# A change to a kernel

A Trainium2 kernel in raw Bass. Each change is traced through the code before it is run; then its result is given, and at the end why.

## The inputs

The reference program's inputs, by name, type and shape:

~~~text
x: float32 [8, 128, 128]
ctx_1024: float32 [8, 120, 128]
L0_attn_Wqkv: float32 [384, 128]
L0_attn_Wg: float32 [16, 128]
L0_attn_bg: float32 [16]
L0_attn_Wb: float32 [16, 128]
L0_attn_bb: float32 [16]
L0_attn_Wout: float32 [128, 128]
L0_xattn_Wq: float32 [128, 128]
L0_xattn_bq: float32 [128]
L0_xattn_Wk: float32 [128, 128]
L0_xattn_bk: float32 [128]
L0_xattn_Wv: float32 [128, 128]
L0_xattn_bv: float32 [128]
L0_xattn_Wo: float32 [128, 128]
L0_xattn_bo: float32 [128]
L0_ffn_W1: float32 [128, 512]
L0_ffn_b1: float32 [512]
L0_ffn_quantum_phases: float32 [512]
L0_ffn_quantum_weights_real: float32 [512]
L0_ffn_quantum_weights_imag: float32 [512]
L0_ffn_W2: float32 [512, 128]
L0_ffn_b2: float32 [128]
L1_attn_W_in: float32 [128, 512]
L1_attn_b_in: float32 [512]
L1_attn_W_x: float32 [256, 32]
L1_attn_b_x: float32 [32]
L1_attn_W_dt: float32 [256, 256]
L1_attn_b_dt: float32 [256]
L1_attn_W_out: float32 [256, 128]
L1_attn_b_out: float32 [128]
L1_attn_A_log: float32 [256, 16]
L1_attn_D_param: float32 [256]
L1_xattn_gamma_media: float32 [128]
L1_xattn_beta_media: float32 [128]
L1_xattn_gamma_lat: float32 [128]
L1_xattn_beta_lat: float32 [128]
L1_xattn_Wq: float32 [128, 1024]
L1_xattn_bq: float32 [1024]
L1_xattn_Wkv: float32 [128, 2048]
L1_xattn_bkv: float32 [2048]
L1_xattn_Wo: float32 [1024, 128]
L1_xattn_bo: float32 [128]
L1_ffn_W_r: float32 [128, 128]
L1_ffn_W_k: float32 [128, 128]
L1_ffn_W_v: float32 [128, 128]
L1_ffn_mu_r: float32 [128]
L1_ffn_mu_k: float32 [128]
~~~

## The kernel

This version passes the check below. Parts that the changes do not touch are left out, as marked.

~~~python
from contextlib import ExitStack
import numpy as np
import concourse.bass as bass
from concourse import mybir
F32 = mybir.dt.float32
BF16 = mybir.dt.bfloat16
ALU = mybir.AluOpType
ACT = mybir.ActivationFunctionType
AX = mybir.AxisListType
P = 128
B, T, D = 8, 128, 128
BT = B * T
HB = B // 2
BANK = 512
H, DH = 16, 8
C = 8
NC = T // C
TC = 120
NM = TC // 16
NK = NM * 16
FF = 512
NF = FF // P
DI = 256
NH = DI // P
NS = 16
XH = 8
KV = TC + T
EPS = 1e-5
TWO_PI = float(2 * np.pi)
PI_F = float(np.nextafter(np.float32(np.pi), np.float32(0)))
ROUND = 1.5 * 2.0 ** 23
PACKS = {
# ... lines 33 to 42 left out
ROWS = ["bo0", "b2", "b_out", "bo1", "g_med", "be_med", "g_lat", "be_lat"]
def columns(pack):
    at, out = 0, {}
    for name, n in PACKS[pack]:
        out[name] = (at, n)
        at += n
    return out, at
def decoder(nc, first, x, early, context, fold, late, rows, out):
    with ExitStack() as ctx:
        sems = {}
        def S(name):
            if name not in sems:
                sems[name] = ctx.enter_context(nc.semaphore(name))
            return sems[name]
        def sb(name, shape, dt=F32):
            return ctx.enter_context(nc.sbuf_tensor(name, shape, dt))
# ... lines 59 to 64 left out
        def W(name):
            pack, at, w = where[name]
            return tiles[pack][:, at:at + w]
        row_in = sb("rows_in", [P, len(ROWS), D])
        pick = sb("pick_wide", [3 * 2 * NS, 2 * NS, P], BF16)
        ident = W("ident")
# ... lines 71 to 93 left out
        arena = sb("arena", [P, 27000])
        ps = ctx.enter_context(nc.psum_tensor("ps", [P, 8 * BANK], F32))
        NORMS = [1, 2, 3, 4, 7, 5, 6]
        PARTS = [(0, HB), (HB, B - 1), (B - 1, B)]
        def normed(n, k=B):
            return NORMS.index(n) * B + k
        def halves(n, g):
            return 2 * (n - 1) + g + 1 + (len(PARTS) - 2) * (n > 5)
        class Arena:
            def __init__(self):
                self.at = 0
            def __call__(self, n):
                self.at += n
                assert self.at <= arena.shape[1], self.at
                return arena[:, self.at - n:self.at]
        def bank(k, n=1):
            return ps[:, k * BANK:(k + n) * BANK]
        def rows_of(ap):
            return ap.rearrange("p (b c) -> p b c", b=B)
        A = Arena()
        qkvt = A(B * (3 * D + 2 * H)).rearrange("p (n b h) -> p n b h", b=B, h=H)
        square = A(2 * T * DH)
        end = A.at
        A.at = 0
        sub_t = A(NC * 2 * DH * C)
        A(NC * 2 * DH)
        done = A.at
        A.at = 0
        u_terms = A(2 * C * DH * (DH + 1)).rearrange("p (n t i j) -> p n t i j", n=2, t=C, i=DH)
        s_terms = A(2 * DH * DH * (C + 1)).rearrange("p (n i j t) -> p n i j t", n=2, i=DH, j=DH)
        assert A.at <= done
        A.at = done
        Kend = A(T * DH).rearrange("p (c t j) -> p c t j", t=C, j=DH)
        assert A.at <= end
        A.at = end
        norm2 = A(2 * T)
        inv = A(2 * T)
        K = A(T * DH).rearrange("p (t j) -> p t j", j=DH)
        Q = A(T * DH).rearrange("p (t j) -> p t j", j=DH)
        gates = A(2 * T)
        decay = A(T * C).rearrange("p (c t i) -> p c t i", t=C, i=C)
        bdecay = A(T * C).rearrange("p (c t i) -> p c t i", t=C, i=C)
        gcum = A(T).rearrange("p (c t) -> p c t", t=C)
        bgcum = A(T).rearrange("p (c t) -> p c t", t=C)
        low = A(T * C).rearrange("p (c t i) -> p c t i", t=C, i=C)
        att = A(T * C).rearrange("p (c t i) -> p c t i", t=C, i=C)
        X = A(T * 2 * DH).rearrange("p (c t n) -> p c t n", t=C, n=2 * DH)
        U = A(T * DH).rearrange("p (c t i) -> p c t i", t=C, i=DH)
        state = A(NC * DH * DH).rearrange("p (c i j) -> p c i j", i=DH, j=DH)
        Qg = A(T * DH).rearrange("p (c t j) -> p c t j", t=C, j=DH)
        NR = NC // 2
# ... lines 145 to 151 left out
        beta = gates[:, T:2 * T].rearrange("p (c t) -> p c t", t=C)
        prods = prod_o.rearrange("p (n j c t i) -> p n j c t i", n=2, j=DH, c=NR, t=C)
        prod_s, prod_a = prods[:, 0], prods[:, 1]
        A = Arena()
# ... lines 156 to 165 left out
        A = Arena()
# ... lines 167 to 184 left out
        A = Arena()
# ... lines 186 to 188 left out
        s5_z = A(2 * 512).rearrange("p (n i) -> p n i", n=2)
        s5_max = A(8).rearrange("p (n h) -> p n h", n=2)
        s5_den = A(8).rearrange("p (n h) -> p n h", n=2)
        s5_rden = A(8).rearrange("p (n h) -> p n h", n=2)
        xpad = A(B * (T + 1)).rearrange("p (b t) -> p b t", b=B)
        mixed = A(2 * BT).rearrange("p (n b t) -> p n b t", n=2, b=B)
        kact = A(BT)
        gate6 = A(BT)
        omm = A(2)
        block = ctx.enter_context(nc.Block())
        @block.sync
        def _(sp):
            soon = 3 * D + 2 * H + 2 + BT // 2
            sp.dma_start(tiles["first"][:, 0:soon], first[:, 0:soon]).then_inc(S("first_in"), 16)
            sp.dma_start(tiles["first"][:, soon:], first[:, soon:]).then_inc(S("second_in"), 16)
            sp.dma_start(xres[:], x).then_inc(S("x_in"), 16)
            sp.dma_start(tiles["early"][:], early).then_inc(S("early_in"), 16)
            sp.dma_start(kv_ctx[0:TC], context).then_inc(S("ctx_in"), 16)
            sp.dma_start(tiles["fold"][:], fold).then_inc(S("fold_in"), 16)
            sp.dma_start(row_in[:], rows.partition_broadcast(P)).then_inc(S("rows_in"), 16)
            sp.dma_start(tiles["late"][:], late).then_inc(S("late_in"), 16)
            for b, end in PARTS:
                sp.wait_ge(S("normed"), normed(6, end))
                sp.dma_start(out[b:end].rearrange("b t c -> t b c"), xrow[:, 0, b:end]).then_inc(S("stored"), 16)
            sp.wait_ge(S("stored"), len(PARTS) * 16)
        @block.vector
        def _(ve):
            count = [0]
            def step(ins):
                count[0] += 1
                ins.then_inc(S("vector_step"), 1)
            def join():
                ve.wait_ge(S("vector_step"), count[0])
            def then(ins):
                step(ins)
                join()
            tt, stt, ts = nc.vector.tensor_tensor, nc.vector.scalar_tensor_tensor, nc.vector.tensor_scalar
            def add_residual(n, g, acc):
                h = slice(g * HB, (g + 1) * HB)
                if n == 1:
                    ve.wait_ge(S("x_in"), 16)
                else:
                    ve.wait_ge(S("residual"), 2 * (n - 2) + g + 1)
                ve.wait_ge(S("projected"), (n - 1) * B + (g + 1) * HB)
                then(tt(xrow[:, n % 2, h], acc.rearrange("p (b c) -> p b c", b=HB), xres[:, h], ALU.add))
            def norms(halves):
                last = None
                for n, g, src, dst, make in halves:
                    if make is not None:
                        make()
                    batches = range(g * HB, (g + 1) * HB)
                    statistics(batches, src)
                    if last:
                        norm_finish(*last)
                    ts(veps[:, g * HB:(g + 1) * HB], mv[:, g * HB:(g + 1) * HB, 1], EPS, None, ALU.add).then_inc(S("var"), 1)
                    last = (n, g, batches, src, dst)
                norm_finish(*last)
            def stage_norms(n, k):
                return [(n, g, xrow[:, n % 2], xrow[:, n % 2], lambda g=g: add_residual(n, g, bank(k + g)))
                        for g in range(2)]
            def statistics(batches, src):
                for b in batches:
                    step(nc.vector.bn_stats(stats[:, b], src[:, b]))
                join()
                for b in batches:
                    step(nc.vector.bn_aggr(mv[:, b], stats[:, b]))
                join()
            def norm_finish(n, part, batches, src, dst):
                ve.wait_ge(S("rstd"), halves(n, part))
                for b in batches:
                    ts(dst[:, b], src[:, b], mv[:, b, 0:1], rstd[:, b:b + 1],
                       ALU.subtract, ALU.mult).then_inc(S("normed"), 1)
                ve.wait_ge(S("normed"), normed(n, batches[-1] + 1))
            for b in range(1, B, 2):
                ve.wait_ge(S("qkv_mm"), b + 1)
                nc.vector.tensor_copy(qkvt[:, :, b], bank(b)[:, 0:3 * D + 2 * H].rearrange("p (n h) -> p n h", h=H)).then_inc(S("qkv_odd"), 1)
            for n in range(2):
                ve.wait_ge(S("square"), n + 1)
                nc.vector.tensor_reduce(norm2[:, n * T:(n + 1) * T],
                                        square[:, n * T * DH:(n + 1) * T * DH].rearrange("p (t j) -> p t j", j=DH),
                                        AX.X, ALU.add).then_inc(S("square_sum"), 1)
            ve.wait_ge(S("square_sum"), 2)
            ts(norm2, norm2, 1e-24, None, ALU.max).then_inc(S("square_sum"), 1)
            ve.wait_ge(S("gates"), 2)
            ve.wait_ge(S("v_turned"), 1)
            step(tt(X[:, :, :, 0:DH], bank(4, 2).rearrange("p (j c t) -> p c t j", j=DH, t=C),
                    beta.unsqueeze(3).to_broadcast([P, NC, C, DH]), ALU.mult))
            ve.wait_ge(S("norm_root"), 1)
            then(nc.vector.reciprocal(inv, norm2))
            for n, dst in ((0, K), (1, Q)):
                tt(dst, bank(2 * n, 2).rearrange("p (j t) -> p t j", j=DH),
                   inv[:, n * T:(n + 1) * T].unsqueeze(2).to_broadcast([P, T, DH]), ALU.mult).then_inc(S("unit"), 1)
            ve.wait_ge(S("unit"), 2)
            Kc = K.rearrange("p (c t) j -> p c t j", t=C)
            at, rows_k = 0, []
            for t in range(1, C):
                n = NC * t * DH
                rows_k.append(gram_k[:, at:at + n].rearrange("p (c i j) -> p c i j", i=t, j=DH))
                at += n
                step(tt(rows_k[-1], Kc[:, :, t:t + 1, :].to_broadcast([P, NC, t, DH]), Kc[:, :, 0:t, :], ALU.mult))
            join()
            ve.wait_ge(S("cleared"), 4)
            for t in range(1, C):
                step(nc.vector.tensor_reduce(low[:, :, t, 0:t], rows_k[t - 1], AX.X, ALU.add))
            ve.wait_ge(S("decayed"), 4)
            join()
            then(tt(low, low, bdecay, ALU.mult))
            ve.wait_ge(S("w_start"), 1)
            for i in range(C - 1):
                left = C - 1 - i
                terms = sub_t[:, 0:NC * left * 2 * DH].rearrange("p (c t n) -> p c t n", c=NC, t=left)
                then(tt(terms, low[:, :, i + 1:, i:i + 1].to_broadcast([P, NC, left, 2 * DH]),
                        X[:, :, i:i + 1, :].to_broadcast([P, NC, left, 2 * DH]), ALU.mult))
                ins = tt(X[:, :, i + 1:, :], X[:, :, i + 1:, :], terms, ALU.subtract)
                if i < C - 2:
                    then(ins)
            ins.then_inc(S("solved"), 1)
            ve.wait_ge(S("solved"), 1)
            ve.wait_ge(S("state_zero"), 1)
            ve.wait_ge(S("k_end"), 1)
            need = [0, 0]
            def half_step(g, ins):
                step(ins)
                need[g] = count[0]
            def half_join(g):
                ve.wait_ge(S("vector_step"), need[g])
            rows_i = [slice(0, DH // 2), slice(DH // 2, DH)]
            HI = DH // 2
            for c in range(NC):
                ut, st = u_terms[:, c % 2], s_terms[:, c % 2]
                if c:
                    for g, h in enumerate(rows_i):
                        ve.wait_ge(S("state_ready"), 2 * (c - 1) + g + 1)
                        half_step(g, tt(ut[:, :, h, 0:DH], X[:, c, :, DH:].unsqueeze(2).to_broadcast([P, C, HI, DH]),
                                        state[:, c, h].unsqueeze(1).to_broadcast([P, C, HI, DH]), ALU.mult))
                    ve.wait_ge(S("u0_laid"), c)
                    for g, h in enumerate(rows_i):
                        half_join(g)
                        nc.vector.tensor_reduce(U[:, c, :, h], ut[:, :, h], AX.X, ALU.add).then_inc(S("u_ready"), 1)
                else:
                    nc.vector.tensor_copy(U[:, c], X[:, c, :, 0:DH]).then_inc(S("u_ready"), 2)
                if c + 1 < NC:
                    for g, h in enumerate(rows_i):
# ... lines 332 to 337 left out
                    for g, h in enumerate(rows_i):
                        half_join(g)
                        nc.vector.tensor_reduce(state[:, c + 1, h], st[:, h], AX.X, ALU.add).then_inc(S("state_ready"), 1)
            for n in range(2):
                ve.wait_ge(S("key0_mm"), n + 1)
                stt(key0[:, n * HB:(n + 1) * HB],
                    bank(n)[:, 0:HB * TC].rearrange("p (b t) -> p b t", b=HB)[:, :, 0:NK], W("bk0"),
                    W("mask_k").unsqueeze(1).to_broadcast([P, HB, NK]), ALU.add, ALU.mult).then_inc(S("key0"), 1)
            for n in range(2):
                ve.wait_ge(S("val0_mm"), n + 1)
                tt(val0[0:NK, n * HB:(n + 1) * HB], bank(2 + n)[0:NK].rearrange("p (b c) -> p b c", b=HB),
                   W("mask_v")[0:NK].unsqueeze(1).to_broadcast([NK, HB, D]), ALU.mult).then_inc(S("val0"), 1)
            ve.wait_ge(S("rows_in"), 16)
            ve.wait_ge(S("fold_bo_mm"), 1)
# ... lines 352 to 359 left out
            join()
            ts(cveps[0:TC], cmv[0:TC, :, 1], EPS, None, ALU.add).then_inc(S("ctx_var"), 1)
            ve.wait_ge(S("o_rows_mm"), 2 * 4)
            nc.vector.tensor_copy(ot.rearrange("p (n i) -> p i n", i=DH)[:, 4:],
                                  bank(1).rearrange("p (i n) -> p i n", i=4)).then_inc(S("o_rows_second"), 1)
            ve.wait_ge(S("o_cols_mm"), 2 * HB)
            nc.vector.tensor_copy(otT[:, 512:], bank(3)).then_inc(S("o_cols_second"), 1)
            norms(stage_norms(1, 4))
            def by_head(ap, g):
                return ap[:, g * HB:(g + 1) * HB].unsqueeze(2).to_broadcast([P, HB, NM, H])
            s2m, s2d, s2r = (ap.rearrange("p (b h) -> p b h", h=H) for ap in (s2_max, s2_den, s2_rden))
            s2e, s2p = (ap.rearrange("p (b m h) -> p b m h", b=B, h=H) for ap in (s2_e, s2_p))
            for g in range(2):
# ... lines 373 to 376 left out
                tt(s2e[:, h], sc.rearrange("p b (m h) -> p b m h", h=H), by_head(s2m, g),
                   ALU.subtract).then_inc(S("score0_shift"), 1)
            for g in range(2):
                h = slice(g * HB, (g + 1) * HB)
# ... lines 381 to 385 left out
            for b in range(B):
                ts(kv_ctx[0:TC, b], cr[0:TC, b], cmv[0:TC, b, 0:1], crstd[0:TC, b:b + 1],
                   ALU.subtract, ALU.mult).then_inc(S("ctx_norm"), 1)
            norms(stage_norms(2, 2))
            def turns_of(k):
                ve.wait_ge(S("angle"), 2 * (k + 1))
                if k >= 2:
                    ve.wait_ge(S("reduced"), k - 1)
                turns = s3_t[:, k % 2]
                then(ts(turns, s3_ang[:, k], 1 / TWO_PI, ROUND, ALU.mult, ALU.add))
                ts(turns, turns, ROUND, TWO_PI, ALU.subtract, ALU.mult).then_inc(S("turns"), 1)
            def clamp(k):
                ang = s3_ang[:, k]
                ve.wait_ge(S("reduced"), k + 1)
                ts(ang, ang, PI_F, -PI_F, ALU.min, ALU.max).then_inc(S("clamped"), 1)
            turns_of(0)
            turns_of(1)
# ... lines 403 to 417 left out
            for g in range(2):
# ... lines 419 to 424 left out
                then(tt(bc_r[0:32, h], bc_r[0:32, h], bc_mid[0:32, h], ALU.subtract))
                nc.vector.tensor_copy(bc_parts[64:96, h], bc_r[0:32, h]).then_inc(S("bc_parts"), 1)
            for n in range(NH):
                ve.wait_ge(S("dt_exp"), n + 1)
                then(ts(dtu[:, n], dt_e[:, n], 1.0, None, ALU.add))
                ts(dtu[:, n], dtu[:, n], 1.0, None, ALU.subtract).then_inc(S("exp_kept"), 1)
                if n == 0:
                    ve.wait_ge(S("exp_kept"), 1)
# ... lines 433 to 448 left out
            def drive_of(k):
                s, n = k // NH, k % NH
                ve.wait_ge(S("b_wide"), s + 1)
                if k >= 3:
                    ve.wait_ge(S("scan"), k - 2)
                tt(drive[:, k % 3], dtu[:, n], b_wide[:, s % 2], ALU.mult).then_inc(S("drive"), 1)
# ... lines 455 to 484 left out
            def shift(k):
                sim = bank(2 * (k % 2), 2).rearrange("p (h n) -> p h n", h=4)[:, :, 0:KV]
                ve.wait_ge(S("sim"), 4 * (k + 1))
                mx = s5_max[:, k % 2]
                then(nc.vector.tensor_reduce(mx, sim, AX.X, ALU.max))
                ts(mx, mx, -float(D) ** -0.5, None, ALU.mult).then_inc(S("sim_max"), 1)
            def add5(b):
                ve.wait_ge(S("y5_part"), 2 * (b + 1))
                if b == 0:
                    ve.wait_ge(S("residual"), 8)
                tt(xrow[:, 1, b], bank(7)[:, (b % 4) * D:(b % 4 + 1) * D], xres[:, b], ALU.add).then_inc(S("y5_out"), 1)
            def stat5(b):
                ve.wait_ge(S("y5_out"), b + 1)
                then(nc.vector.bn_stats(stats[:, b], xrow[:, 1, b]))
                then(nc.vector.bn_aggr(mv[:, b], stats[:, b]))
                for first, last in PARTS:
                    if b == last - 1:
                        ts(veps[:, first:last], mv[:, first:last, 1], EPS, None, ALU.add).then_inc(S("var"), 1)
            def finish5(part):
                norm_finish(5, part, range(*PARTS[part]), xrow[:, 1], xrow[:, 1])
            def mix(part):
                h = slice(*PARTS[part])
                ve.wait_ge(S("one_minus_mu"), 2)
                ve.wait_ge(S("xpad"), part + 2)
                for n in range(2):
                    step(ts(mixed[:, n, h], xpad[:, h, 0:T], omm[:, n:n + 1], None, ALU.mult))
                join()
                for n, mu in enumerate(("mu_k", "mu_r")):
                    stt(mixed[:, n, h], xpad[:, h, 1:], W(mu), mixed[:, n, h], ALU.mult, ALU.add).then_inc(S("mixed"), 1)
            def gated_residual(part):
                first, last = PARTS[part]
                h = slice(first * T, last * T)
                ve.wait_ge(S("recept"), part + 1)
                ve.wait_ge(S("kv_mm"), last)
                then(tt(gate6[:, h], gate6[:, h], bank(2 * part + 1)[:, 0:(last - first) * T], ALU.mult))
                then(tt(xrow[:, 0, first:last], xrow[:, 1, first:last],
                        gate6[:, h].rearrange("p (b c) -> p b c", c=D), ALU.add))
            shift(0)
            for k in range(2 * B):
                ve.wait_ge(S("exp5"), 4 * (k + 1))
                then(nc.vector.reciprocal(s5_rden[:, k % 2], s5_den[:, k % 2]))
                pr = s5_p[:, k % 2]
                tt(pr, pr, s5_rden[:, k % 2].unsqueeze(2).to_broadcast([P, 4, KV]), ALU.mult).then_inc(S("prob5"), 1)
                if k >= 4 and k % 2 == 0:
                    add5(k // 2 - 2)
# ... lines 530 to 538 left out
                if k >= 2:
                    ve.wait_ge(S("z5_mm"), k - 1)
                nc.vector.tensor_copy(s5_pT[:, k % 2, 1], bank(5)).then_inc(S("probT5_lat"), 1)
            stat5(B - 2)
            mix(0)
# ... lines 544 to 549 left out
            for part, (first, last) in enumerate(PARTS):
                gated_residual(part)
                statistics(range(first, last), xrow[:, 0])
                if part:
                    norm_finish(6, part - 1, range(*PARTS[part - 1]), xrow[:, 0], xrow[:, 0])
                ts(veps[:, first:last], mv[:, first:last, 1], EPS, None, ALU.add).then_inc(S("var"), 1)
            norm_finish(6, part, range(first, last), xrow[:, 0], xrow[:, 0])
        @block.gpsimd
        def _(po):
            count = [0]
            def step(ins):
                count[0] += 1
                ins.then_inc(S("pool_step"), 1)
            def join():
                po.wait_ge(S("pool_step"), count[0])
            def then(ins):
                step(ins)
                join()
            tt, ts = nc.gpsimd.tensor_tensor, nc.gpsimd.tensor_scalar
            nc.gpsimd.memset(low, 0.0).then_inc(S("cleared"), 1)
            nc.gpsimd.memset(att, 0.0).then_inc(S("cleared"), 1)
            nc.gpsimd.memset(mhalf[:], -0.5).then_inc(S("cleared"), 1)
# ... lines 572 to 587 left out
            then(tt(bgcum, gcum, beta, ALU.mult))
            ts(bgcum, bgcum, -1.0, None, ALU.mult).then_inc(S("decayed"), 1)
            tt(bdecay, decay, beta.unsqueeze(3).to_broadcast([P, NC, C, C]), ALU.mult).then_inc(S("decayed"), 1)
            po.wait_ge(S("decayed"), 4)
            po.wait_ge(S("unit"), 1)
            tt(X[:, :, :, DH:], K.rearrange("p (c t) j -> p c t j", t=C),
               bgcum.unsqueeze(3).to_broadcast([P, NC, C, DH]), ALU.mult).then_inc(S("w_start"), 1)
            po.wait_ge(S("unit"), 2)
            Kc = K.rearrange("p (c t) j -> p c t j", t=C)
            Qc = Q.rearrange("p (c t) j -> p c t j", t=C)
            at = 0
            for t in range(C):
                n = NC * (t + 1) * DH
                tt(gram_q[:, at:at + n].rearrange("p (c i j) -> p c i j", i=t + 1, j=DH),
                   Qc[:, :, t:t + 1, :].to_broadcast([P, NC, t + 1, DH]), Kc[:, :, 0:t + 1, :],
                   ALU.mult).then_inc(S("gram_q"), 1)
                at += n
            po.wait_ge(S("square_sum"), 3)
            tt(Kend, Kc, decay[:, :, C - 1, :].unsqueeze(3).to_broadcast([P, NC, C, DH]), ALU.mult).then_inc(S("k_end"), 1)
            step(tt(Qg, Qc, gcum.unsqueeze(3).to_broadcast([P, NC, C, DH]), ALU.mult))
            po.wait_ge(S("att_raw"), C)
            step(tt(att, att, decay, ALU.mult))
            join()
            po.wait_ge(S("unit"), 2)
            po.wait_ge(S("solved"), 1)
            for c in range(NC):
                if c:
                    po.wait_ge(S("state_ready"), 2 * c)
                if c >= NR:
                    po.wait_ge(S("o_mm"), c - NR + 1)
                tt(prod_s[:, :, c % NR].rearrange("p j t i -> p t i j"), Qg[:, c].unsqueeze(2).to_broadcast([P, C, DH, DH]),
                   state[:, c].unsqueeze(1).to_broadcast([P, C, DH, DH]), ALU.mult).then_inc(S("prods"), 1)
                po.wait_ge(S("u_ready"), 2 * (c + 1))
                tt(prod_a[:, :, c % NR].rearrange("p j t i -> p t i j"), att[:, c].unsqueeze(2).to_broadcast([P, C, DH, C]),
                   U[:, c].rearrange("p j i -> p i j").unsqueeze(1).to_broadcast([P, C, DH, C]),
                   ALU.mult).then_inc(S("prods"), 1)
            def power(n, g):
                h = slice(g * HB, (g + 1) * HB)
                po.wait_ge(S("var"), halves(n, g))
                tt(rstd[:, h], veps[:, h], mhalf[:, h], ALU.pow).then_inc(S("rstd"), 1)
            def residual(n, g, bias):
                h = slice(g * HB, (g + 1) * HB)
                po.wait_ge(S("normed"), normed(n - 1, (g + 1) * HB))
                tt(xres[:, h], xrow[:, (n - 1) % 2, h], bias.unsqueeze(1).to_broadcast([P, HB, D]),
                   ALU.add).then_inc(S("residual"), 1)
# ... lines 633 to 641 left out
            then(tt(s3_th, s3_th, s3_sin, ALU.subtract))
            ts(s3_th, s3_th, PI_F, -PI_F, ALU.min, ALU.max).then_inc(S("theta"), 1)
            po.wait_ge(S("theta"), 1)
            then(ts(s3_bias, W("b1"), 0.1, None, ALU.mult))
# ... lines 646 to 657 left out
            then(tt(s3_cf, s3_cf, W("w_im"), ALU.mult))
            ts(s3_cf, s3_cf, 0.1, None, ALU.mult).then_inc(S("gate_factor"), 1)
            power(2, 0)
            power(2, 1)
            def reduce_angle(k):
                po.wait_ge(S("turns"), k + 1)
                tt(s3_ang[:, k], s3_ang[:, k], s3_t[:, k % 2], ALU.subtract).then_inc(S("reduced"), 1)
            for g in range(2):
                residual(3, g, row_in[:, ROWS.index("b2")])
# ... lines 667 to 672 left out
            for n in range(NH):
                ts(diag_d[:, n], ident, W("d_skip")[:, n:n + 1], None, ALU.mult).then_inc(S("diag_d"), 1)
            po.wait_ge(S("normed"), normed(3))
            nc.gpsimd.memset(fade.rearrange("p n (b t) -> p (n b) t", t=T)[:, :, 0:1], 0.0).then_inc(S("fade_zero"), 1)
# ... lines 677 to 682 left out
            po.wait_ge(S("exp_kept"), 2)
            tt(dtu[:, 1], dt_e[:, 1], dtu[:, 1], ALU.subtract).then_inc(S("exp_lost"), 1)
            for k in range(NS * NH - 1):
                s = k // NH
# ... lines 687 to 715 left out
        def _(ac):
            act = nc.scalar.activation
            tables = [0]
            def table_of(function):
                if tables[0]:
                    ac.wait_ge(S("table"), tables[0])
                act(table[:], ident[:, 0:1], function).then_inc(S("table"), 1)
                tables[0] += 1
            def columns_out(n, g):
                ac.wait_ge(S("turned"), (n - 1) * B + HB * (g + 1))
                act(xcol[:, g * HB:(g + 1) * HB], bank(6 + g).rearrange("p (b t) -> p b t", b=HB),
                    ACT.Copy).then_inc(S("xcol"), 1)
            for b in range(0, B, 2):
                ac.wait_ge(S("qkv_mm"), b + 1)
                act(qkvt[:, :, b], bank(b)[:, 0:3 * D + 2 * H].rearrange("p (n h) -> p n h", h=H), ACT.Copy).then_inc(S("qkv_even"), 1)
            ac.wait_ge(S("gates_turned"), 1)
            for n, dst in enumerate((gates[:, 0:T], gates[:, T:])):
                act(dst, bank(6)[:, n * T:(n + 1) * T], ACT.Sigmoid, bias=W("gate_bias")[:, n:n + 1]).then_inc(S("gates"), 1)
            for n in range(2):
                ac.wait_ge(S("kq_turned"), n + 1)
                act(square[:, n * T * DH:(n + 1) * T * DH].rearrange("p (t j) -> p j t", j=DH),
                    bank(2 * n, 2).rearrange("p (j t) -> p j t", j=DH), ACT.Square).then_inc(S("square"), 1)
            ac.wait_ge(S("square_sum"), 3)
            act(norm2, norm2, ACT.Sqrt).then_inc(S("norm_root"), 1)
            for dst, sem, k in ((fold_qk, "fold_qk", 0), (fold_vo, "fold_vo", 2)):
                for g in range(2):
                    ac.wait_ge(S(sem + "_mm"), 4 * (g + 1))
                    act(dst[:, 4 * g:4 * g + 4], bank(k + g).rearrange("p (h c) -> p h c", h=4), ACT.Copy).then_inc(S(sem), 1)
            ac.wait_ge(S("fold_bq_mm"), 1)
            act(fold_bq[:], bank(4)[:, 0:XH], ACT.Copy).then_inc(S("fold_bq"), 1)
            ac.wait_ge(S("late_in"), 16)
            act(pick[:], W("pick")[0:96].unsqueeze(2).to_broadcast([96, 2 * NS, P]), ACT.Copy).then_inc(S("pick"), 1)
            ac.wait_ge(S("cleared"), 4)
            at = 0
# ... lines 750 to 754 left out
                at += NC * (t + 1)
            def outputs_out(g):
                ac.wait_ge(S("o_mm"), NR * (g + 1))
                act(osb.rearrange("p (i t) -> p i t", i=DH)[:, :, g * 64:(g + 1) * 64],
                    bank(6 + g).rearrange("p (t i) -> p i t", i=DH), ACT.Copy).then_inc(S("osb"), 1)
            ac.wait_ge(S("solved"), 1)
            for c in range(NC - 1):
                if c == NC - 2:
                    outputs_out(0)
                if c:
                    if c >= 3:
                        ac.wait_ge(S("u_ready"), 2 * (c - 1))
                    act(u_terms[:, c % 2, :, :, DH], X[:, c, :, 0:DH], ACT.Copy).then_inc(S("u0_laid"), 1)
                    ac.wait_ge(S("state_ready"), 2 * c)
                else:
                    ac.wait_ge(S("state_zero"), 1)
                act(s_terms[:, c % 2, :, :, C], state[:, c], ACT.Copy, scale=gcum[:, c, C - 1:C]).then_inc(S("s_laid"), 1)
            ac.wait_ge(S("u_ready"), 2 * (NC - 2))
            act(u_terms[:, (NC - 1) % 2, :, :, DH], X[:, NC - 1, :, 0:DH], ACT.Copy).then_inc(S("u0_laid"), 1)
# ... lines 774 to 796 left out
            def angle(k, blocks=(0, 1)):
                for m in blocks:
                    f = 2 * (k % 2) + m
                    ac.wait_ge(S("hid_mm"), 2 * k + m + 1)
                    act(s3_ang[:, k, m * 512:(m + 1) * 512], bank(s3_banks[k] + m), ACT.Identity,
                        bias=s3_bias[:, f:f + 1], scale=0.1).then_inc(S("angle"), 1)
            def rectified(k):
                for m in range(2):
                    f = 2 * (k % 2) + m
                    ac.wait_ge(S("gated"), 2 * k + m + 1)
                    act(s3_act[:, f, k // 2 * 512:(k // 2 + 1) * 512], s3_ang[:, k, m * 512:(m + 1) * 512], ACT.Relu,
                        bias=W("b1")[:, f:f + 1]).then_inc(S("act3"), 1)
# ... lines 809 to 852 left out
            def wide(s):
                ac.wait_ge(S("wide_mm"), 2 * s + 1)
                if s >= 2:
                    ac.wait_ge(S("drive"), NH * (s - 1))
                act(b_wide[:, s % 2], bank(4, 2), ACT.Copy).then_inc(S("b_wide"), 1)
                ac.wait_ge(S("wide_mm"), 2 * s + 2)
                if s >= 2:
                    ac.wait_ge(S("read_out"), NH * (s - 1))
                act(c_wide[:, s % 2], bank(6, 2), ACT.Copy).then_inc(S("c_wide"), 1)
# ... lines 862 to 882 left out
            def latents_out(g):
                ac.wait_ge(S("turned"), 3 * B + HB * (g + 1))
                act(kvT[:, g * HB:(g + 1) * HB, TC:], bank(6 + g).rearrange("p (b t) -> p b t", b=HB), ACT.Identity,
                    bias=W("be_lat"), scale=W("g_lat")).then_inc(S("kvT_lat"), 1)
            def queries_out(g, k):
                for h in range(XH):
                    ac.wait_ge(S("q5_mm"), g * XH + h + 1)
                    act(s5_q[:, h, g * 512:(g + 1) * 512], bank(k + h % 4), ACT.Identity,
                        bias=fold_bq[:, h:h + 1]).then_inc(S("q5"), 1)
            def exponentials(k):
                ac.wait_ge(S("sim_max"), k + 1)
                if k >= 2:
                    ac.wait_ge(S("probT5_mm"), 8 * (k - 1))
                for h in range(4):
                    act(s5_p[:, k % 2, h], bank(2 * (k % 2), 2).rearrange("p (h n) -> p h n", h=4)[:, h, 0:KV],
                        ACT.Exp, bias=s5_max[:, k % 2, h:h + 1], scale=float(D) ** -0.5,
                        accum_out=s5_den[:, k % 2, h:h + 1]).then_inc(S("exp5"), 1)
            def turned_out(j):
                ac.wait_ge(S("probT5_mm"), 8 * (j + 1))
                if j >= 2:
                    ac.wait_ge(S("z5_mm"), j - 1)
                act(s5_pT[0:TC, j % 2, 0], bank(4)[0:TC], ACT.Copy).then_inc(S("probT5_ctx"), 1)
            def mixed_out(j):
                ac.wait_ge(S("z5_mm"), j + 1)
                if j >= 2:
                    ac.wait_ge(S("y5_part"), j - 1)
                act(s5_z[:, j % 2], bank(6), ACT.Copy).then_inc(S("z5"), 1)
# ... lines 910 to 915 left out
            def columns6_out(part):
                first, last = PARTS[part]
                ac.wait_ge(S("turned"), 4 * B + last)
                act(xpad[:, first:last, 1:], bank(2 * part)[:, 0:(last - first) * T].rearrange("p (b t) -> p b t", t=T),
                    ACT.Copy).then_inc(S("xpad"), 1)
            def square6(part):
                first, last = PARTS[part]
                kg = kact[:, first * T:last * T]
                ac.wait_ge(S("k6_mm"), part + 1)
                act(kg, bank(2 * part + 1)[:, 0:(last - first) * T], ACT.Relu).then_inc(S("k_relu"), 1)
                ac.wait_ge(S("k_relu"), part + 1)
                act(kg, kg, ACT.Square).then_inc(S("k_act"), 1)
            def sigmoid6(part):
                first, last = PARTS[part]
                ac.wait_ge(S("r6_mm"), last)
                act(gate6[:, first * T:last * T], bank(2 * part)[:, 0:(last - first) * T], ACT.Sigmoid).then_inc(S("recept"), 1)
# ... lines 932 to 951 left out
        def _(pe):
            mm, turn = nc.tensor.matmul, nc.tensor.transpose
            xT = W("xT").rearrange("p (b t) -> p b t", b=B)
            def turn_half(n, g):
                for b in range(g * HB, (g + 1) * HB):
                    pe.wait_ge(S("normed"), normed(n, b + 1))
                    turn(bank(6, 2)[:, b * T:(b + 1) * T], xrow[:, n % 2, b], ident).then_inc(S("turned"), 1)
            pe.wait_ge(S("first_in"), 16)
            for b in range(B):
                if b == HB:
                    pe.wait_ge(S("second_in"), 16)
                mm(bank(b)[:, 0:3 * D + 2 * H], xT[:, b], W("w_qkvgb"), start=True, stop=True).then_inc(S("qkv_mm"), 1)
            pe.wait_ge(S("qkv_even"), B // 2)
            pe.wait_ge(S("qkv_odd"), B // 2)
            for n in range(2):
                ins = turn(bank(6)[:, n * T:(n + 1) * T], qkvt[:, 3 * DH + n].rearrange("p b h -> p (b h)"), ident)
            ins.then_inc(S("gates_turned"), 1)
            for n, (k, sem) in enumerate(((1, "kq_turned"), (0, "kq_turned"), (2, "v_turned"))):
                for j in range(DH):
                    ins = turn(bank(2 * n, 2)[:, j * T:(j + 1) * T],
                               qkvt[:, k * DH + j].rearrange("p b h -> p (b h)"), ident)
                ins.then_inc(S(sem), 1)
            pe.wait_ge(S("fold_in"), 16)
            pe.wait_ge(S("unit"), 2)
            fq, fk = (W(n).rearrange("p (h c) -> p h c", h=XH) for n in ("wq1T", "wk1T"))
            fv, fo = (W(n).rearrange("p (h c) -> p h c", h=XH) for n in ("wv1T", "wo1"))
            for h in range(XH):
                mm(bank(0, 2)[:, h * D:(h + 1) * D], fq[:, h], fk[:, h], start=True, stop=True).then_inc(S("fold_qk_mm"), 1)
            for h in range(XH):
                mm(bank(2, 2)[:, h * D:(h + 1) * D], fv[:, h], fo[:, h], start=True, stop=True).then_inc(S("fold_vo_mm"), 1)
            pe.wait_ge(S("vector_step"), 1)
            for h in range(XH):
                ins = mm(bank(4)[:, h:h + 1], fk[:, h], W("bq1")[:, h:h + 1], start=True, stop=True)
            ins.then_inc(S("fold_bq_mm"), 1)
            for h in range(XH):
                ins = mm(bank(5)[:, 0:D], W("bv1")[:, h:h + 1].to_broadcast([P, P]), fo[:, h],
                         start=(h == 0), stop=(h == XH - 1))
            ins.then_inc(S("fold_bo_mm"), 1)
            pe.wait_ge(S("fold_qk"), 2)
            pe.wait_ge(S("early_in"), 16)
# ... lines 992 to 1020 left out
            for i in range(DH):
                turn(bank(0, 2)[:, i * P:(i + 1) * P], osb[:, i * T:(i + 1) * T], ident).then_inc(S("o_rows_mm"), 1)
            pe.wait_ge(S("o_rows"), 1)
            pe.wait_ge(S("o_rows_second"), 1)
            pe.wait_ge(S("val0"), 2)
            for b in range(B):
                turn(bank(2, 2)[:, b * T:(b + 1) * T], ot[:, b * D:(b + 1) * D], ident).then_inc(S("o_cols_mm"), 1)
            pe.wait_ge(S("fold_bq"), 1)
            pe.wait_ge(S("fold_bo"), 1)
# ... lines 1030 to 1043 left out
            for b in range(B):
                if b % HB == 0:
                    pe.wait_ge(S("prob0"), b // HB + 1)
                turn(bank(4, 2)[0:NK, b * T:(b + 1) * T], s2_p[:, b * NK:(b + 1) * NK], ident).then_inc(S("probT0_mm"), 1)
            for b in range(B):
                if b % HB == 0:
# ... lines 1050 to 1058 left out
            def hidden(k, blocks=(0, 1)):
                g = k // 2
                pe.wait_ge(S("xcol"), 2 + g + 1)
                for m in blocks:
                    f = 2 * (k % 2) + m
                    mm(bank(s3_banks[k] + m), W("w1")[:, f * P:(f + 1) * P], xcol[:, g * HB:(g + 1) * HB],
                       start=True, stop=True).then_inc(S("hid_mm"), 1)
            def project3(g):
                pe.wait_ge(S("act3"), NF * (g + 1))
                for b in range(g * HB, (g + 1) * HB):
                    for f in range(NF):
                        ins = mm(bank(0, 2)[:, b * D:(b + 1) * D], s3_act[:, f, b * T:(b + 1) * T], w2[:, f],
                                 start=(f == 0), stop=(f == NF - 1))
                    ins.then_inc(S("projected"), 1)
# ... lines 1073 to 1080 left out
            def project4(n, g, k, sem):
                mm(bank(k), W("w_in")[:, n * P:(n + 1) * P], xcol[:, g * HB:(g + 1) * HB],
                   start=True, stop=True).then_inc(S(sem), 1)
# ... lines 1084 to 1107 left out
            def widen(s):
                for n, sem in enumerate(("b_wide", "c_wide")):
                    if s:
                        pe.wait_ge(S(sem), s)
                    for g in range(2):
                        ins = mm(bank(4 + 2 * n + g), pick[:, n * NS + s], bc_parts[0:96, g * 512:(g + 1) * 512],
                                 start=True, stop=True)
                    ins.then_inc(S("wide_mm"), 1)
# ... lines 1116 to 1160 left out
            def turn_latents(g):
                for b in range(g * HB, (g + 1) * HB):
                    pe.wait_ge(S("normed"), normed(7, b + 1))
                    turn(bank(6, 2)[:, b * T:(b + 1) * T], kv_lat[:, b], ident).then_inc(S("turned"), 1)
            def queries(g, k):
                pe.wait_ge(S("kvT_lat"), g + 1)
                for h in range(XH):
                    if h >= 4:
                        pe.wait_ge(S("q5"), g * XH + h - 3)
                    mm(bank(k + h % 4), fold_qk[:, h], kvT[:, g * HB:(g + 1) * HB, TC:],
                       start=True, stop=True).then_inc(S("q5_mm"), 1)
# ... lines 1172 to 1175 left out
            def similar(k):
                b, g = k // 2, k % 2
                if k >= 2:
                    pe.wait_ge(S("exp5"), 4 * (k - 1))
                for h in range(4):
                    mm(bank(2 * (k % 2), 2)[:, h * 256:h * 256 + KV], s5_q[:, 4 * g + h, b * T:(b + 1) * T], kvT[:, b],
                       start=True, stop=True).then_inc(S("sim"), 1)
            def turn6(part):
                first, last = PARTS[part]
                for b in range(first, last):
                    pe.wait_ge(S("normed"), normed(5, b + 1))
                    turn(bank(2 * part)[:, (b - first) * T:(b - first + 1) * T], xrow[:, 1, b], ident).then_inc(S("turned"), 1)
            def mix6(part):
                first, last = PARTS[part]
                pe.wait_ge(S("mixed"), 2 * part + 1)
                mm(bank(2 * part + 1)[:, 0:(last - first) * T], W("w_k"), mixed[:, 0, first:last],
                   start=True, stop=True).then_inc(S("k6_mm"), 1)
                pe.wait_ge(S("mixed"), 2 * part + 2)
                for b in range(first, last):
                    mm(bank(2 * part)[:, (b - first) * D:(b - first + 1) * D], mixed[:, 1, b], W("w_r"),
                       start=True, stop=True).then_inc(S("r6_mm"), 1)
            def out6(part):
                first, last = PARTS[part]
                pe.wait_ge(S("k_act"), part + 1)
                for b in range(first, last):
                    mm(bank(2 * part + 1)[:, (b - first) * D:(b - first + 1) * D], kact[:, b * T:(b + 1) * T], W("w_v"),
                       start=True, stop=True).then_inc(S("kv_mm"), 1)
            def turn_probabilities(k):
                pe.wait_ge(S("prob5"), k + 1)
                if k:
                    pe.wait_ge(S("probT5_ctx"), k)
                    pe.wait_ge(S("probT5_lat"), k)
                for h in range(4):
                    turn(bank(4)[0:TC, h * T:(h + 1) * T], s5_p[:, k % 2, h, 0:TC], ident).then_inc(S("probT5_mm"), 1)
                    turn(bank(5)[:, h * T:(h + 1) * T], s5_p[:, k % 2, h, TC:], ident).then_inc(S("probT5_mm"), 1)
            def mix_context(j):
                b = j // 2
                if j == 0:
                    pe.wait_ge(S("kv_lat"), 1)
                    pe.wait_ge(S("kv_ctx"), 1)
                else:
                    pe.wait_ge(S("z5"), j)
                pe.wait_ge(S("probT5_ctx"), j + 1)
                mm(bank(6), kv_ctx[0:TC, b], s5_pT[0:TC, j % 2, 0], start=True, stop=False)
                pe.wait_ge(S("probT5_lat"), j + 1)
                mm(bank(6), kv_lat[:, b], s5_pT[:, j % 2, 1], start=False, stop=True).then_inc(S("z5_mm"), 1)
# ... lines 1222 to 1254 left out
_INS = ["first", "x", "early", "context", "fold", "late", "rows"]
def layout(i):
    i = {k: np.asarray(v) for k, v in i.items()}
    def col(v):
        return v.reshape(-1, P).T
    def blocks(w):
        return w.reshape(-1, P, w.shape[-1]).transpose(1, 0, 2).reshape(P, -1)
    def tall(w):
        out = np.zeros((P,) + w.shape[1:], w.dtype)
        out[:w.shape[0]] = w
        return out
    def heads_t(w):
        return w.reshape(D, XH, D).transpose(2, 1, 0).reshape(D, -1)
    ch, tok = np.arange(P), np.arange(P)
    mask = (ch[:, None] // DH == tok[None, :] % H).astype(np.float32)
    v = {
        "xT": i["x"].transpose(2, 0, 1).reshape(P, BT),
        "w_qkvgb": np.concatenate([i["L0_attn_Wqkv"].reshape(3, H, DH, D).transpose(3, 0, 2, 1).reshape(D, 3 * D), i["L0_attn_Wg"].T, i["L0_attn_Wb"].T], 1),
        "gate_bias": np.stack([np.tile(i["L0_attn_bg"], B), np.tile(i["L0_attn_bb"], B)], 1),
# ... lines 1274 to 1292 left out
        "pick": tall(np.tile(np.eye(2 * NS, dtype=np.float32), (3, 1))),
# ... lines 1294 to 1301 left out
def kernel(**inputs):
# ... lines 1303 to 1307 left out
    for name in _INS:
        a = np.ascontiguousarray(packs[name])
        arrays[f"in_{name}_dram"] = a
        args.append(nc.dram_tensor(f"in_{name}_dram", a.shape, mybir.dt.from_np(a.dtype), kind="ExternalInput").ap())
    args.append(nc.dram_tensor("out_0_dram", (B, T, D), F32, kind="ExternalOutput").ap())
# ... lines 1313 to 1316 left out
~~~

## The check

Each version is built for the chip and then run in the instruction-level simulator with its race detector on. The run must end, and the outputs must be finite and agree with the reference within bounds. A version can fail by a data race, a semaphore race, a deadlock, NaN or inf, wrong values, a read of memory that it has not written, or a refusal by the build. The simulator fills memory that was never written with NaN and refuses most reads of bytes that still belong to an earlier tile. The race detector takes semaphore waits and drains, with what follows from them, as order. Queue order serves between TensorE's matmuls and transposes, except in the row-tile case below; on another engine it does not order a compute instruction's write after an earlier compute instruction's read, whatever the distance. It also counts as data races, when nothing orders them, two engines on one PSUM bank and 32-partition quadrant, reads included; two matmuls from different row tiles of one tiling mode into one bank and quadrant; and two Pool instructions in which different Q7 cores both read or both write the same 16 partitions, the cores being counted from each operand's start partition. A wait on an engine's compute instruction covers its earlier compute instructions. Most reads of SBUF or PSUM bytes last written under another tensor's name are refused, padding included.

## Change 1, to the kernel above

~~~diff
--- before.py
+++ after.py
@@ -124,6 +124,8 @@
         assert A.at <= done
         A.at = done
         Kend = A(T * DH).rearrange("p (c t j) -> p c t j", t=C, j=DH)
+        NP = 3
+        sub_p = A(NP * 2 * DH * C)
         assert A.at <= end
         A.at = end
         norm2 = A(2 * T)
@@ -195,6 +197,12 @@
         kact = A(BT)
         gate6 = A(BT)
         omm = A(2)
+        def substitute(tt, then, room, first_chunk, end, i):
+            n, left, cs = end - first_chunk, C - 1 - i, slice(first_chunk, end)
+            terms = room[:, 0:n * left * 2 * DH].rearrange("p (c t n) -> p c t n", c=n, t=left)
+            then(tt(terms, low[:, cs, i + 1:, i:i + 1].to_broadcast([P, n, left, 2 * DH]),
+                    X[:, cs, i:i + 1, :].to_broadcast([P, n, left, 2 * DH]), ALU.mult))
+            return tt(X[:, cs, i + 1:, :], X[:, cs, i + 1:, :], terms, ALU.subtract)
         block = ctx.enter_context(nc.Block())
         @block.sync
         def _(sp):
@@ -263,21 +271,22 @@
                 ve.wait_ge(S("qkv_mm"), b + 1)
                 nc.vector.tensor_copy(qkvt[:, :, b], bank(b)[:, 0:3 * D + 2 * H].rearrange("p (n h) -> p n h", h=H)).then_inc(S("qkv_odd"), 1)
             for n in range(2):
+                h = slice(n * T, (n + 1) * T)
                 ve.wait_ge(S("square"), n + 1)
-                nc.vector.tensor_reduce(norm2[:, n * T:(n + 1) * T],
-                                        square[:, n * T * DH:(n + 1) * T * DH].rearrange("p (t j) -> p t j", j=DH),
+                nc.vector.tensor_reduce(norm2[:, h], square[:, n * T * DH:(n + 1) * T * DH].rearrange("p (t j) -> p t j", j=DH),
                                         AX.X, ALU.add).then_inc(S("square_sum"), 1)
-            ve.wait_ge(S("square_sum"), 2)
-            ts(norm2, norm2, 1e-24, None, ALU.max).then_inc(S("square_sum"), 1)
+                ve.wait_ge(S("square_sum"), n + 1)
+                ts(norm2[:, h], norm2[:, h], 1e-24, None, ALU.max).then_inc(S("floored"), 1)
+            for n, dst in ((0, K), (1, Q)):
+                h = slice(n * T, (n + 1) * T)
+                ve.wait_ge(S("norm_root"), n + 1)
+                then(nc.vector.reciprocal(inv[:, h], norm2[:, h]))
+                tt(dst, bank(2 * n, 2).rearrange("p (j t) -> p t j", j=DH),
+                   inv[:, h].unsqueeze(2).to_broadcast([P, T, DH]), ALU.mult).then_inc(S("unit"), 1)
             ve.wait_ge(S("gates"), 2)
             ve.wait_ge(S("v_turned"), 1)
-            step(tt(X[:, :, :, 0:DH], bank(4, 2).rearrange("p (j c t) -> p c t j", j=DH, t=C),
-                    beta.unsqueeze(3).to_broadcast([P, NC, C, DH]), ALU.mult))
-            ve.wait_ge(S("norm_root"), 1)
-            then(nc.vector.reciprocal(inv, norm2))
-            for n, dst in ((0, K), (1, Q)):
-                tt(dst, bank(2 * n, 2).rearrange("p (j t) -> p t j", j=DH),
-                   inv[:, n * T:(n + 1) * T].unsqueeze(2).to_broadcast([P, T, DH]), ALU.mult).then_inc(S("unit"), 1)
+            tt(X[:, :, :, 0:DH], bank(4, 2).rearrange("p (j c t) -> p c t j", j=DH, t=C),
+               beta.unsqueeze(3).to_broadcast([P, NC, C, DH]), ALU.mult).then_inc(S("beta_v"), 1)
             ve.wait_ge(S("unit"), 2)
             Kc = K.rearrange("p (c t) j -> p c t j", t=C)
             at, rows_k = 0, []
@@ -292,14 +301,12 @@
                 step(nc.vector.tensor_reduce(low[:, :, t, 0:t], rows_k[t - 1], AX.X, ALU.add))
             ve.wait_ge(S("decayed"), 4)
             join()
-            then(tt(low, low, bdecay, ALU.mult))
+            tt(low, low, bdecay, ALU.mult).then_inc(S("low_ready"), 1)
+            ve.wait_ge(S("low_ready"), 1)
             ve.wait_ge(S("w_start"), 1)
+            ve.wait_ge(S("beta_v"), 1)
             for i in range(C - 1):
-                left = C - 1 - i
-                terms = sub_t[:, 0:NC * left * 2 * DH].rearrange("p (c t n) -> p c t n", c=NC, t=left)
-                then(tt(terms, low[:, :, i + 1:, i:i + 1].to_broadcast([P, NC, left, 2 * DH]),
-                        X[:, :, i:i + 1, :].to_broadcast([P, NC, left, 2 * DH]), ALU.mult))
-                ins = tt(X[:, :, i + 1:, :], X[:, :, i + 1:, :], terms, ALU.subtract)
+                ins = substitute(tt, then, sub_t, 0, NC - NP, i)
                 if i < C - 2:
                     then(ins)
             ins.then_inc(S("solved"), 1)
@@ -316,6 +323,8 @@
             HI = DH // 2
             for c in range(NC):
                 ut, st = u_terms[:, c % 2], s_terms[:, c % 2]
+                if c == NC - NP:
+                    ve.wait_ge(S("solved_last"), 1)
                 if c:
                     for g, h in enumerate(rows_i):
                         ve.wait_ge(S("state_ready"), 2 * (c - 1) + g + 1)
@@ -602,9 +611,17 @@
                    Qc[:, :, t:t + 1, :].to_broadcast([P, NC, t + 1, DH]), Kc[:, :, 0:t + 1, :],
                    ALU.mult).then_inc(S("gram_q"), 1)
                 at += n
-            po.wait_ge(S("square_sum"), 3)
+            po.wait_ge(S("square_sum"), 2)
             tt(Kend, Kc, decay[:, :, C - 1, :].unsqueeze(3).to_broadcast([P, NC, C, DH]), ALU.mult).then_inc(S("k_end"), 1)
             step(tt(Qg, Qc, gcum.unsqueeze(3).to_broadcast([P, NC, C, DH]), ALU.mult))
+            po.wait_ge(S("low_ready"), 1)
+            po.wait_ge(S("w_start"), 1)
+            po.wait_ge(S("beta_v"), 1)
+            for i in range(C - 1):
+                ins = substitute(tt, then, sub_p, NC - NP, NC, i)
+                if i < C - 2:
+                    then(ins)
+            ins.then_inc(S("solved_last"), 1)
             po.wait_ge(S("att_raw"), C)
             step(tt(att, att, decay, ALU.mult))
             join()
@@ -728,15 +745,17 @@
             for b in range(0, B, 2):
                 ac.wait_ge(S("qkv_mm"), b + 1)
                 act(qkvt[:, :, b], bank(b)[:, 0:3 * D + 2 * H].rearrange("p (n h) -> p n h", h=H), ACT.Copy).then_inc(S("qkv_even"), 1)
+            for n in range(2):
+                ac.wait_ge(S("kq_turned"), n + 1)
+                act(square[:, n * T * DH:(n + 1) * T * DH].rearrange("p (t j) -> p j t", j=DH),
+                    bank(2 * n, 2).rearrange("p (j t) -> p j t", j=DH), ACT.Square).then_inc(S("square"), 1)
             ac.wait_ge(S("gates_turned"), 1)
             for n, dst in enumerate((gates[:, 0:T], gates[:, T:])):
                 act(dst, bank(6)[:, n * T:(n + 1) * T], ACT.Sigmoid, bias=W("gate_bias")[:, n:n + 1]).then_inc(S("gates"), 1)
             for n in range(2):
-                ac.wait_ge(S("kq_turned"), n + 1)
-                act(square[:, n * T * DH:(n + 1) * T * DH].rearrange("p (t j) -> p j t", j=DH),
-                    bank(2 * n, 2).rearrange("p (j t) -> p j t", j=DH), ACT.Square).then_inc(S("square"), 1)
-            ac.wait_ge(S("square_sum"), 3)
-            act(norm2, norm2, ACT.Sqrt).then_inc(S("norm_root"), 1)
+                ac.wait_ge(S("floored"), n + 1)
+                h = slice(n * T, (n + 1) * T)
+                act(norm2[:, h], norm2[:, h], ACT.Sqrt).then_inc(S("norm_root"), 1)
             for dst, sem, k in ((fold_qk, "fold_qk", 0), (fold_vo, "fold_vo", 2)):
                 for g in range(2):
                     ac.wait_ge(S(sem + "_mm"), 4 * (g + 1))
@@ -761,6 +780,8 @@
             for c in range(NC - 1):
                 if c == NC - 2:
                     outputs_out(0)
+                if c == NC - NP:
+                    ac.wait_ge(S("solved_last"), 1)
                 if c:
                     if c >= 3:
                         ac.wait_ge(S("u_ready"), 2 * (c - 1))
@@ -963,14 +984,15 @@
                 mm(bank(b)[:, 0:3 * D + 2 * H], xT[:, b], W("w_qkvgb"), start=True, stop=True).then_inc(S("qkv_mm"), 1)
             pe.wait_ge(S("qkv_even"), B // 2)
             pe.wait_ge(S("qkv_odd"), B // 2)
-            for n in range(2):
-                ins = turn(bank(6)[:, n * T:(n + 1) * T], qkvt[:, 3 * DH + n].rearrange("p b h -> p (b h)"), ident)
-            ins.then_inc(S("gates_turned"), 1)
             for n, (k, sem) in enumerate(((1, "kq_turned"), (0, "kq_turned"), (2, "v_turned"))):
                 for j in range(DH):
                     ins = turn(bank(2 * n, 2)[:, j * T:(j + 1) * T],
                                qkvt[:, k * DH + j].rearrange("p b h -> p (b h)"), ident)
                 ins.then_inc(S(sem), 1)
+                if n == 1:
+                    for m in range(2):
+                        ins = turn(bank(6)[:, m * T:(m + 1) * T], qkvt[:, 3 * DH + m].rearrange("p b h -> p (b h)"), ident)
+                    ins.then_inc(S("gates_turned"), 1)
             pe.wait_ge(S("fold_in"), 16)
             pe.wait_ge(S("unit"), 2)
             fq, fk = (W(n).rearrange("p (h c) -> p h c", h=XH) for n in ("wq1T", "wk1T"))
@@ -979,7 +1001,7 @@
                 mm(bank(0, 2)[:, h * D:(h + 1) * D], fq[:, h], fk[:, h], start=True, stop=True).then_inc(S("fold_qk_mm"), 1)
             for h in range(XH):
                 mm(bank(2, 2)[:, h * D:(h + 1) * D], fv[:, h], fo[:, h], start=True, stop=True).then_inc(S("fold_vo_mm"), 1)
-            pe.wait_ge(S("vector_step"), 1)
+            pe.wait_ge(S("beta_v"), 1)
             for h in range(XH):
                 ins = mm(bank(4)[:, h:h + 1], fk[:, h], W("bq1")[:, h:h + 1], start=True, stop=True)
             ins.then_inc(S("fold_bq_mm"), 1)
~~~

### Trace

1. The diff in order.
 - Arena: adds `NP = 3` and `sub_p`, 384 floats, after `Kend`.
 - Helper `substitute`: reads `low` and `X`, writes a terms room and `X` for a chunk range.
 - Vector norms: `square_sum` now counts to 2 and a new `floored` counts to 2. `inv`, K and Q are made per half on `norm_root` 1 and 2. The beta*V product moves after `unit`, under a new `beta_v`.
 - Vector solve: `low_ready` is new and chunks 0 to 12 are solved. The chunk loop waits `solved_last` at c = 13.
 - Pool: `square_sum` 3 becomes 2 before `Kend`. Chunks 13 to 15 are solved in `sub_p`, with `solved_last`.
 - Scalar: squares come before the sigmoids, Sqrt is done per half, and a `solved_last` wait is added at c = 13.
 - TensorE: the gate turns move between the q turns and the v turns. The fold_bq wait becomes `beta_v`.

2. Arena offsets, in floats. `qkvt` is 8*(384+32) = 3328, at 0..3328. `square` is 2048, at 3328..5376, so `end` = 5376. `sub_t` is 2048 plus 256, so `done` = 2304. `u_terms` 1152 plus `s_terms` 1152 gives 2304, which satisfies the assert. `Kend` is 2304..3328 and `sub_p` is 3328..3712, within `end`. For i = 0, `substitute` needs 13*7*16 = 1456 of `sub_t` and 3*7*16 = 336 of `sub_p`. Both fit.

3. Does `sub_p` overwrite `square` too early? Its first 384 floats belong to the first half of `square`, read by the Vector reduce with n = 0. Pool waits `po.wait_ge(S("square_sum"), 2)`, and only the two reduces now increment that semaphore. The scalar squares precede those reduces through `square`. Closed.

4. The norm chain. Vector floors half n after `square_sum` n+1 and increments `floored`. Scalar waits `floored` n+1, takes the Sqrt and increments `norm_root`. Vector waits `norm_root` n+1, then takes the reciprocal through `then`. Scalar reads PSUM banks 0 to 3 for the squares before either Sqrt on its FIFO queue, and a wait on `norm_root` covers those earlier instructions. Vector reads of banks 0..1 and 2..3 are therefore ordered after Scalar's. TensorE turned k and q there before `kq_turned`, and the fold matmuls rewrite the banks only after `unit` 2. No conflict.

5. Gate turns. TensorE issues k (banks 0,1), q (banks 2,3), gates (bank 6), then v (banks 4,5). Scalar waits `gates_turned` 1 before reading bank 6, while TensorE is in banks 4 and 5. Vector reads banks 4 and 5 after `v_turned` 1. The fold_bq matmul into bank 4 waits `beta_v` 1, which is that read. The bank 5 matmuls follow the same wait.

6. What did the old order of beta*V guarantee, and who relied on it? Formerly Vector did `ve.wait_ge(S("v_turned"), 1)` before producing K and Q, so `unit` 2 implied that all v turns had finished. Now `unit` 2 is reached through `kq_turned`, `square`, `floored` and `norm_root` only, and the `v_turned` wait comes after both `unit` increments. So any consumer of `unit` that overwrites something the v turns read has lost an order.

7. What do the v turns read? `turn(..., qkvt[:, k * DH + j]...)` with k = 2 reads rows 16 to 23 of `qkvt`. Each row is B*H = 128 floats, so the bytes are floats 2048..3072. `Kend` occupies 2304..3328: v rows 18 to 23 and gate rows 24 and 25. Pool writes it with `tt(Kend, Kc, decay[...])...then_inc(S("k_end"), 1)`.

8. Which waits precede that Pool write? Printed ones, apart from the wait on Pool's own `pool_step` inside `then`, are `decayed` 4, `unit` 1, `unit` 2 and `square_sum` 2.
 - `unit` 2: Vector, after `norm_root` 2, as in step 6. No v turn in its past.
 - `square_sum` 2: after `square` 2, after `kq_turned` 2. TensorE's v turns are later in its queue.
 - `decayed`: the two printed increments are Pool instructions built from `gcum`, `decay` and `beta`. `beta` comes from `gates`, which waits `gates_turned`. The diff puts that increment ahead of the v turns, so even this path no longer covers anything about v. Before, it preceded v as well, and only `unit` supplied the order.
 - Part of Pool's earlier code (lines 572 to 587) is left out. No printed Pool wait names `v_turned`, `beta_v` or a fold semaphore before `Kend`.

9. Could some other chain reach back? The `beta_v` wait on Pool stands after `Kend` and `Qg`. TensorE's later events (`fold_qk_mm` and on) are waited on by Scalar after its second Sqrt, so they are not in the past of `norm_root` 2. TensorE itself waits nothing from Pool before the v turns, so there is no reverse order either. The eight v reads will normally be long finished in time, since Pool first does the X half and eight gram products, but no semaphore says so. A detector that takes only waits and drains as order sees a TensorE read and a Pool write of floats 2304..3072 unordered.

10. The rest, briefly. `sub_t` from Vector covers 0..1456 after Vector has waited `v_turned`, so it is ordered. Pool's solve reads `low` after `low_ready` 1, its own X half after `w_start` 1, and Vector's half after `beta_v` 1. Each dependent step except the last uses `then`, and all operands are 128 partitions in SBUF, legal for Pool. X chunks 0..12 and 13..15 are disjoint.

11. Deadlock? Vector waits `solved_last` at c = 13. After `Qg`, Pool reaches it needing, besides its own steps, only `low_ready`, `w_start` and `beta_v`, all issued earlier. Scalar's wait at c = 13 comes before `outputs_out(0)` at c = 14, and Pool's `att_raw` need is served before Scalar's `solved` wait as far as the printed position shows. No cycle. Chunks 13..15 are read by Vector and Scalar only after `solved_last`; the last-chunk `u_terms` copy follows in Scalar's order.

12. Weighing. Values and liveness look sound. The one fault found is the lost order between TensorE's v turns reading `qkvt` rows 18 to 23 and Pool's `Kend` write. It holds on every schedule for a detector working by semaphore order, and only an unseen wait in lines 572 to 587 could close it. The forecast is a data race in SBUF at `Kend`.

Verdict before the run: it fails with a data race (chance of passing: 8 in 100).

### Result

The version failed with a data race.

~~~text
RaceCondition: Single-core race (core 0)
WRITE(arena) without proper synchronization with prior op READ(arena) which is PE instruction #29, but this WRITE is only synchronized with PE instructions through #26.
Prior Instruction I-2387 :  PE Matmult out=[dt.float32@ps_set+2304:[[4096, 128], [1, 128]]] in=[dt.float32@first_in_set+1442:[[1570, 128], [1, 128]], dt.float32@arena_set+2304:[[27000, 128], [1, 128]]] start_tensor_calc=True stop_tensor_calc=True is_transpose=True tile_size=(128, 128) tile_position=(0, 0) 
Current Instruction I-1362 :  PL TensorTensor wait:S[square_sum]>=2 out=[dt.float32@arena_set+2304:[[27000, 128], [1, 1024]]] in=[dt.float32@arena_set+5888:[[27000, 128], [1, 1024]], dt.float32@arena_set+8248:[[27000, 128], [64, 16], [1, 8], [0, 8]]] op=AluOpType.mult  update:S[k_end]++1
~~~

## Trying a fix

Steps 6 to 9 found this fault. PE #29, I-2387, is the v turn with j = 2, reading arena floats 2304 to 2431; Pool's `Kend` write, I-1362, is ordered only through #26, the last gate turn. Pool needs `v_turned` 1 before that write.

~~~diff
--- before.py
+++ after.py
@@ -613,4 +613,5 @@
                 at += n
             po.wait_ge(S("square_sum"), 2)
+            po.wait_ge(S("v_turned"), 1)
             tt(Kend, Kc, decay[:, :, C - 1, :].unsqueeze(3).to_broadcast([P, NC, C, DH]), ALU.mult).then_inc(S("k_end"), 1)
             step(tt(Qg, Qc, gcum.unsqueeze(3).to_broadcast([P, NC, C, DH]), ALU.mult))
~~~

The last v turn increments `v_turned`, so one wait covers all eight reads of `qkvt` before `Kend` is written. TensorE waits on nothing from Pool between its gate turns and that increment, so no cycle arises, and no count or space changes. The remaining risk is a second lost order behind this one, such as an alias of `sub_p` or of the Gram products in left-out lines; the printed orders for banks 4 to 6, `X` and `low` hold. Chance of passing: 88 in 100.

The patched version passed the check.

The run confirms that the one wait leaves no fault in the simulator; the patched version was not run on a chip. The patch cures the fault: `v_turned` rises on the last v turn, so all eight reads precede the `Kend` write. It gives up the overlap of that write with the v turns. Moving Pool's `beta_v` wait ahead of `Kend` would also close it, with more order than needed.

## Why change 1 failed

A write on one engine needs a semaphore path from the earlier read of the same bytes on another. The check and its message state this. Before the change, Vector ran `ve.wait_ge(S("v_turned"), 1)` ahead of both `unit` increments, so Pool's `unit` waits carried the order. The Trainium skill's architecture overview calls unsynchronised access by independent engines a real hazard. A chip is therefore exposed too, though whether v would be corrupted depends on timing (not run).

The trace in hindsight. Steps 6 to 8 decided it. Step 6 is false in one word: `unit` 2 is not reached through `kq_turned`, `square`, `floored` and `norm_root` "only". Scalar's wait on `gates_turned` stands before its Sqrts, so `unit` also covers the gate turns, which agrees with the message. The conclusion about the v turns is unaffected. Six of the eight v turns touch the overlap. Step 8 is false where it says that the diff puts the `gates_turned` increment ahead of the v turns and that the path through `gates` "no longer" covers v: the increment stood ahead of them before the change too, as the step's next sentence says, and the diff only moves it behind the k and q turns. Step 8 left lines 572 to 587 open; the message shows that they hold no wait that reaches a v turn. Step 11 rested partly on left-out lines for `att_raw`; the run of the patched version settles in the simulator that the solve split neither hangs nor races.

To carry over. When a producer is moved ahead of its engine's wait on another engine, list every consumer of its semaphore that relied on that wait indirectly.
